# A change to a kernel

A Trainium2 kernel in Tile. Each change is traced through the code before it is run; then its result is given, and at the end why.

## The inputs

From the reference program:

~~~python
kernel_name = 'mk_metaformer_d2_conv_nchw256_4e482f'
~~~

The reference program's inputs, by name, type and shape:

~~~text
x: float32 [4, 256, 64, 64]
L0_conv_w_off: float32 [27, 256, 3, 3]
L0_conv_b_off: float32 [27]
L0_conv_w_conv: float32 [256, 256, 3, 3]
L0_ffn_U_i: float32 [256, 256]
L0_ffn_V_i: float32 [256, 256]
L0_ffn_b_i: float32 [256]
L0_ffn_U_f: float32 [256, 256]
L0_ffn_V_f: float32 [256, 256]
L0_ffn_b_f: float32 [256]
L0_ffn_U_c: float32 [256, 256]
L0_ffn_V_c: float32 [256, 256]
L0_ffn_b_c: float32 [256]
L0_ffn_U_o: float32 [256, 256]
L0_ffn_V_o: float32 [256, 256]
L0_ffn_b_o: float32 [256]
L1_conv_w: float32 [256, 3]
L1_conv_gamma: float32 [256]
L1_conv_beta: float32 [256]
L1_conv_running_mean: float32 [256]
L1_conv_running_var: float32 [256]
L1_ffn_U_i: float32 [256, 256]
L1_ffn_V_i: float32 [256, 256]
L1_ffn_b_i: float32 [256]
L1_ffn_U_f: float32 [256, 256]
L1_ffn_V_f: float32 [256, 256]
L1_ffn_b_f: float32 [256]
L1_ffn_U_c: float32 [256, 256]
L1_ffn_V_c: float32 [256, 256]
L1_ffn_b_c: float32 [256]
L1_ffn_U_o: float32 [256, 256]
L1_ffn_V_o: float32 [256, 256]
L1_ffn_b_o: float32 [256]
~~~

## The kernel

This version passes the check below. Parts that the changes do not touch are left out, as marked.

~~~python
from contextlib import ExitStack
import numpy as np
import concourse.bass as bass
import concourse.tile as tile
from concourse import bass_isa, mybir
from concourse._compat import with_exitstack
from concourse.bass import ds
from concourse.masks import make_identity
F32 = mybir.dt.float32
I32 = mybir.dt.int32
AF = mybir.ActivationFunctionType
ALU = mybir.AluOpType
AX = mybir.AxisListType
PSUM = bass.MemoryType.PSUM
DRAM = bass.MemoryType.DRAM
P = 128
B, C, H, W = 4, 256, 64, 64
T = H * W
NC = C // P
K = 9
NOM = 27
R = H // 2
# ... lines 23 to 28 stand in the diff
TOL = 2e-6
def inv_sqrt(nc, pool, v, n):
    y = pool.tile([P, n], F32, name="nwy", tag=f"nwy{n}")
    t = pool.tile([P, n], F32, name="nwt", tag=f"nwt{n}")
    nc.vector.tensor_scalar(y.bitcast(I32), v.bitcast(I32), -0.5, float(0x5F3759DF), ALU.mult, ALU.add)
# ... lines 34 to 38 left out
def row_stats(nc, pool, xs, eps, out=None):
    n = sum(x.shape[1] for x in xs)
    st = pool.tile([P, n, 6], F32, name="st", tag=f"st{n}")
    i = 0
    for x in xs:
        for j in range(x.shape[1]):
            nc.vector.bn_stats(st[:, i], x[:, j])
            i += 1
    return norm_of(nc, pool, st, eps, out)
def norm_of(nc, pool, st, eps, out=None):
# ... lines 49 to 52 left out
    low = pool.tile([P, n], F32, name="low", tag=f"low{n}")
# ... lines 54 to 57 left out
    nc.vector.scalar_tensor_tensor(v, d, C / 4.0, v, ALU.mult, ALU.add)
    nc.vector.tensor_scalar(v, v, 1.0 / C, eps, ALU.mult, ALU.add)
    rs = inv_sqrt(nc, pool, v, n)
    nc.vector.scalar_tensor_tensor(low, s, -0.5, rs, ALU.mult, ALU.mult)
    if out is not None:
        nc.vector.tensor_scalar(out[0], s, 0.5, None, ALU.mult)
        nc.vector.tensor_copy(out[1], rs)
# ... lines 65 to 78 stand in the diff
    def borders():
        zero = vp.tile([P, 2 * C], F32, name="zero", tag="vt", bufs=3)
        nc.vector.memset(zero, 0.0)
        for i in range(B):
            tab = tabs[i]
            nc.sync.dma_start(tab[0], zero[:TY])
            nc.sync.dma_start(tab[TX - 1], zero[:TY])
            nc.sync.dma_start(tab[1, :, 0:C], zero[:TY, 0:C])
            nc.sync.dma_start(tab[TX - 2, :, C:], zero[:TY, C:])
            for y in (0, 1, TY - 2, TY - 1):
# ... lines 89 to 96 stand in the diff
        xt = cm_p.tile([P, 2, NC, P], F32, name="xc", tag="cm")
# ... lines 98 to 104 stand in the diff
                    zp[:, e],
                    xt[:, e, k],
                    woff[:, k],
                    start=(e + k == 0),
                    stop=(e + k == NC),
                    skip_group_check=True,
                )
        nc.scalar.copy(z, zp)
    def offsets(c0, z, lo, hi):
        n = z.shape[2]
        todo = []
# ... lines 116 to 125 left out
        last = {t[0]: i for i, t in enumerate(todo)}
# ... lines 127 to 163 left out
        over = whole.bitcast(F32)
# ... lines 165 to 200 left out
    N = len(groups)
    tiles_of, norms = {}, {}
    def load(g, engine):
        if g < N:
            c, n = groups[g][2:]
            tiles_of[g] = [gp.tile([P, n, C], F32, name="xb", tag="square") for _ in range(2)]
            for e, x in enumerate(tiles_of[g]):
                engine.dma_start(x, x_in[:, e * W + c : e * W + c + n])
    def stats(g):
        if g < N:
            xs, n = tiles_of[g], groups[g][3]
            rs, low = row_stats(nc, sm, xs, 1e-6)
            norms[g] = [(x[:, j], rs, low, e * n + j) for j in range(n) for e, x in enumerate(xs)]
    def norm(g, n):
        for x, rs, low, j in norms[g][:n]:
# ... lines 216 to 221 left out
    nc.sync.dma_start(first, grid[1])
    borders()
    stats(0)
    stats(1)
    norm(0, 2)
    xt = turned(*(x[:, 0] for x in tiles_of[0]))
    summed, sampled, ready = None, [], []
# ... lines 229 to 235 stand in the diff
                norm(g + 1, -(-2 * groups[g + 1][3] // n))
            now = xt
            if nxt is not None:
                xt = turned(*(x[:, (j + 1) % n] for x in nxt))
            taps(z[:, :, j], now)
            if j == 0 and summed is not None:
                ready += offsets(*summed)
        summed = (c, z, lo, hi)
# ... lines 244 to 247 left out
        for o, w in sampled:
            keep(o, w)
        sampled = [(o, samples(o, om.pop(o))) for o in ready]
        ready = []
    nc.sync.dma_start(wconv, w_conv)
    for o, w in sampled:
# ... lines 254 to 342 stand in the diff
    def __call__(self, ins):
        i = ins.ins
        if i.engine in self.last:
            self.tc.add_manual_dep(
                i,
                self.last[i.engine],
# ... lines 349 to 351 left out
        self.last[i.engine] = i.name
class Ordered:
    class Engine:
        def __init__(self, engine, after):
            self.engine, self.after = engine, after
        def __getattr__(self, name):
            op = getattr(self.engine, name)
            def told(*args, **kw):
                ins = op(*args, **kw)
                self.after(ins)
                return ins
            return told
    def __init__(self, nc, after):
        self.nc = nc
        for e in ("tensor", "vector", "scalar", "gpsimd", "sync"):
            setattr(self, e, Ordered.Engine(getattr(nc, e), after))
    def __getattr__(self, name):
        return getattr(self.nc, name)
def lstm_weights(nc, pool, U, V, bias, tag="", late=lambda ins: None):
    Us = pool.tile([P, NC, 3, C], F32, name=f"Us{tag}")
    Vs = pool.tile([P, NC, 3, C], F32, name=f"Vs{tag}")
    bs = pool.tile([P, 3, NC], F32, name=f"bs{tag}")
    for g in range(3):
        late(nc.sync.dma_start(Us[:, :, g, :], U[g].rearrange("(k p) m -> p k m", p=P)))
        late(nc.sync.dma_start(Vs[:, :, g, :], V[g].rearrange("(k p) m -> p k m", p=P)))
        with nc.allow_non_contiguous_dma(reason="256 numbers"):
            late(nc.sync.dma_start(bs[:, g, :], bias[g].rearrange("(m p) -> p m", p=P)))
# ... lines 379 to 386 stand in the diff
                    nc.tensor.matmul(
                        G[g][:, m],
                        Us[:, k, g, m * P : (m + 1) * P],
                        x[:, k],
                        start=(g == gs[0] and m == 0 and k == 0),
# ... lines 392 to 399 stand in the diff
                    nc.tensor.matmul(
                        G[g][:, m],
                        Vs[:, k, g, m * P : (m + 1) * P],
                        h[:, k],
                        start=False,
                        stop=(g == gs[-1] and m == NC - 1 and k == NC - 1),
                        skip_group_check=True,
                    )
def update(nc, pool, shape, G, bs, h, cell, out):
    tg = pool.tile(shape, F32, name="tg", tag="tg")
    ti = pool.tile(shape, F32, name="ti", tag="ti")
    to = pool.tile(shape, F32, name="to", tag="to")
    hc = pool.tile(shape, F32, name="hc", tag="hc")
    th = pool.tile(shape, F32, name="th", tag="th")
    nc.vector.tensor_mul(hc, h, cell)
    for t, g, f in ((tg, 2, AF.Tanh), (ti, 0, AF.Sigmoid)):
        for m in range(NC):
            nc.scalar.activation(t[:, m], G[g][:, m], f, bias=bs[:, g, m : m + 1])
    nc.vector.tensor_mul(tg, tg, ti)
    nc.vector.tensor_add(cell, hc, tg)
    for m in range(NC):
        nc.scalar.activation(to[:, m], G[1][:, m], AF.Sigmoid, bias=bs[:, 1, m : m + 1])
    nc.scalar.activation(th, cell, AF.Tanh)
    nc.vector.tensor_mul(out, to, th)
def segments(x):
# ... lines 425 to 431 stand in the diff
def shift(nc, to, guess):
# ... lines 433 to 511 stand in the diff
        nc.vector.tensor_sub(d, end, guess)
        nc.vector.tensor_mul(d, d, d)
        ok = st.tile([P, NC, P], F32, name="ok", tag="th")
        nc.vector.tensor_scalar(
            segments(ok)[:, :, :, 0 : R - 1],
            segments(d)[:, :, :, 0 : R - 1],
            TOL * TOL,
            None,
            ALU.is_le,
            ALU.add,
            accum_out=cnt[:, i : i + 1],
        )
def gated_lstm(tc, pools, const, weights, src, dst, cnt, gate):
# ... lines 525 to 534 stand in the diff
            t0 = ORDER[b * NB]
            nc.sync.dma_start(ring[:, b % 3], src[:, t0 : t0 + NB])
    def store(b):
        t0 = ORDER[b * NB]
        nc.sync.dma_start(dst[:, t0 : t0 + NB], ring[:, b % 3])
    sts, normal, turned, cms = {}, {}, {}, {}
    def gated(b, j):
        if b >= NBATCH:
            return
# ... lines 544 to 552 stand in the diff
            normal[b] = norm_of(nc, sm, sts.pop(b), 1e-5)
    def norm(b, p):
        if b < NBATCH:
            xn = yp.tile([P, 2, C], F32, name="xn", tag="xn")
            for i in range(2):
                normalize(nc, xn[:, i], ring[:, b % 3, 2 * p + i], *normal[b], 2 * p + i)
            turned[b, p] = xn
# ... lines 560 to 566 stand in the diff
            turned[b, p] = pt
    def keep(b, p):
        if b < NBATCH:
# ... lines 570 to 576 stand in the diff
            del cms[b, j // 2]
        return G
    cell = st.tile(shape, F32, name="cell", tag="cell")
    cguess = st.tile(shape, F32, name="cguess", tag="cguess")
    hguess = st.tile(shape, F32, name="hguess", tag="hguess")
    h = st.tile(shape, F32, name="h", tag="h", bufs=3)
    hc = st.tile(shape, F32, name="hc", tag="hc")
# ... lines 584 to 595 left out
    G, c, last = project_step(0), cguess, None
    def put(b, j, out):
        ht = ps_ms.tile([P, C], F32, name="ht", tag="ms")
# ... lines 599 to 628 left out
    for n in range(N):
        b, j = divmod(n, NB)
        recur(nc, G, Vs, h)
        tg, ti, to, th = (st.tile(shape, F32, name=t, tag=t) for t in ("tg", "ti", "to", "th"))
# ... lines 633 to 646 left out
        if n + 1 < N:
            hc = st.tile(shape, F32, name="hc", tag="hc")
            nc.vector.tensor_mul(hc, h, c)
            G = project_step(n + 1)
# ... lines 651 to 657 left out
        last = (b, j, out) if n >= WARM else None
        spare(b, j)
    put(*last)
    store(last[0])
    count_held(nc, st, cnt, ((h, hguess), (cell, cguess)))
class Gate:
    def __init__(self, tc, pools, const, params):
# ... lines 665 to 671 stand in the diff
        self.sum = kp.tile([B, 2, C], F32, name="gsum", tag="gsum")
        nc.vector.memset(self.sum, 0.0)
# ... lines 674 to 701 stand in the diff
    def gates(self):
        nc = self.tc.nc
        ident = self.const[0]
        sm, ps_ms, wk, gp = (self.pools[n] for n in ("small", "misc", "median", "square"))
        ws, scale, rmean, beta = self.params
# ... lines 707 to 711 left out
        mx = wk.tile([P, C], F32, name="mx", tag="mx")
        nc.vector.tensor_max(mx, self.mx[:, 0], self.mx[:, 1])
        pm = ps_ms.tile([P, NC, P], F32, name="pm", tag="ms")
        for k in range(NC):
            nc.tensor.transpose(pm[:, k], mx[:, k * P : (k + 1) * P], ident)
# ... lines 717 to 723 stand in the diff
        me = u[:, :, :, 0]
        nc.vector.tensor_scalar(me, pq[:, 0].rearrange("p k i -> p i k"), 1.0 / T, None, ALU.mult)
        va = wk.tile([P, B * NC], F32, name="va", tag="va")
        va3 = va.rearrange("p (i k) -> p i k", i=B)
        nc.vector.scalar_tensor_tensor(va3, me, float(T), me, ALU.mult, ALU.mult)
        nc.vector.tensor_sub(va3, pq[:, 1].rearrange("p k i -> p i k"), va3)
        nc.vector.tensor_scalar(va, va, 1.0 / (T - 1.0), 1e-30, ALU.mult, ALU.max)
# ... lines 731 to 745 left out
        for n, place in enumerate((P * NU // 2 - 1, P * NU // 2)):
# ... lines 747 to 770 left out
        gt = wk.tile([P, B, NC], F32, name="gt", tag="gt")
        nc.scalar.activation(gt, z, AF.Sigmoid)
        G2 = wk.tile([P, NC, P], F32, name="G2", tag="G2")
        pg = ps_ms.tile([P, C], F32, name="gp", tag="ms")
        for k in range(NC):
            nc.vector.tensor_copy(
                G2[:, k].rearrange("p (i r) -> p i r", i=B), gt[:, :, k : k + 1].to_broadcast([P, B, R])
            )
# ... lines 779 to 785 stand in the diff
def channel_mean(nc, out, mean_w, x):
    for k in range(NC):
        nc.tensor.matmul(out, mean_w, x[:, k], start=(k == 0), stop=(k == NC - 1))
def over_chunks(ap):
    a = ap.unsqueeze(1)
    return a.to_broadcast([a.shape[0], NC, *a.shape[2:]])
def project_all(nc, G, Us, x):
    for g in GATES:
        for m in range(NC):
            for k in range(NC):
                nc.tensor.matmul(
# ... lines 797 to 801 left out
                    skip_group_check=True,
# ... lines 803 to 815 left out
def lstm_in_order(tc, X, const, U, V, bias):
    nc = tc.nc
    _, mean_w, _, eps5 = const
    shape = [P, NC, B]
    with ExitStack() as ctx:
        wp = ctx.enter_context(tc.tile_pool(name="ow", bufs=1))
        wk = ctx.enter_context(tc.tile_pool(name="ok", bufs=2))
        st = ctx.enter_context(tc.tile_pool(name="os", bufs=3))
        ps_g = ctx.enter_context(tc.tile_pool(name="op_g", bufs=1, space=PSUM))
        ps_s = ctx.enter_context(tc.tile_pool(name="op_s", bufs=2, space=PSUM))
        Us, Vs, bs = lstm_weights(nc, wp, U, V, bias)
        hist = wp.tile([P, NC, B, W + 1], F32, name="hist")
        cell = wp.tile(shape, F32, name="ocell")
# ... lines 829 to 835 left out
            mean = ps_s.tile([P, B, W], F32, name="mean", tag="st")
            channel_mean(nc, mean, mean_w, d)
            nc.vector.tensor_sub(d, d, over_chunks(mean))
            sq = wk.tile([P, NC, B, W], F32, name="sq", tag="sq")
# ... lines 840 to 854 left out
def channel_gate(tc, X, const, w, gamma, beta, mean, var):
    nc = tc.nc
    _, mean_w, eps6, eps5 = const
    NB = 512
    NU = NC * 3
    BIG = 3.0e38
    with ExitStack() as ctx:
        wp = ctx.enter_context(tc.tile_pool(name="gw", bufs=1))
        dram = ctx.enter_context(tc.tile_pool(name="gd", bufs=2, space=DRAM))
        yp = ctx.enter_context(tc.tile_pool(name="gy", bufs=1))
        wk = ctx.enter_context(tc.tile_pool(name="gk", bufs=2))
        ps = ctx.enter_context(tc.tile_pool(name="gp", bufs=4, space=PSUM))
# ... lines 867 to 873 left out
        scale = wp.tile([P, NC], F32, name="scale")
# ... lines 875 to 885 left out
                sq = wk.tile([P, NC, NB], F32, name="sq", tag="sq")
# ... lines 887 to 937 left out
            gate = wk.tile([P, NC], F32, name="gate", tag="gate")
# ... lines 939 to 945 left out
        cp = ctx.enter_context(tc.tile_pool(name="oc", bufs=1))
        X = cp.tile([P, NC, B, T], F32, name="X")
        ident = cp.tile([P, P], F32, name="oident")
# ... lines 949 to 955 left out
        const = (ident, mean_w, eps6, eps5)
# ... lines 957 to 988 left out
def metaformer_kernel(ctx: ExitStack, tc: tile.TileContext, a: dict, out: bass.AP):
    nc = tc.nc
    fp = ctx.enter_context(tc.tile_pool(name="flag", bufs=1))
    dr = ctx.enter_context(tc.tile_pool(name="dram", bufs=1, space=DRAM))
    cnt = fp.tile([P, 2, 2], F32, name="cnt")
    x1 = dr.tile([P, NTILE, C], F32, name="x1d")
    x2 = dr.tile([P, NTILE, C], F32, name="x2d")
    ffn = [[[a[f"L{layer}_ffn_{kind}_{g}"] for g in "ioc"] for kind in "UVb"] for layer in range(2)]
    gate = [a[f"L1_conv_{n}"] for n in ("w", "gamma", "beta", "running_mean", "running_var")]
    with ExitStack() as main:
        def pool(name, bufs, space=None):
            kw = {} if space is None else {"space": space}
            return main.enter_context(tc.tile_pool(name=name, bufs=bufs, **kw))
        cp = pool("const", 1)
        pools = {
            "chunk": pool("chunk", 2),
# ... lines 1005 to 1011 stand in the diff
            "keep": pool("keep", 1),
# ... lines 1013 to 1021 stand in the diff
        make_identity(nc, ident)
        from_above = cp.tile([P, P], F32, name="from_above")
        nc.vector.tensor_copy(from_above[:, 1:], ident[:, : P - 1])
        nc.vector.memset(from_above.rearrange("p (i r) -> p i r", i=B)[:, :, 0:1], 0.0)
        from_below = cp.tile([P, P], F32, name="from_below")
# ... lines 1027 to 1033 stand in the diff
        nc.sync.dma_start(woff, a["w_off"].rearrange("(n p) k o -> p n (k o)", p=P))
        ones = cp.tile([1, P], F32, name="ones")
        nc.vector.memset(ones, 1.0)
        brow = cp.tile([1, 2 * OC, NOM], F32, name="brow")
        nc.sync.dma_start(
            brow, a["b_off"].rearrange("(a b o) -> a b o", a=1, b=1).to_broadcast([1, 2 * OC, NOM])
        )
# ... lines 1041 to 1047 stand in the diff
        vec = []
        for name, v in zip(("gamma", "beta", "rmean", "rvar"), gate[1:]):
            t = cp.tile([P, NC], F32, name=name)
            with nc.allow_non_contiguous_dma(reason="256 numbers"):
                nc.sync.dma_start(t, v.rearrange("(k p) -> p k", p=P))
            vec.append(t)
        gamma, beta, rmean, rvar = vec
        nc.vector.tensor_scalar(rvar, rvar, 1e-5, None, ALU.add)
# ... lines 1056 to 1062 stand in the diff
    bad = fp.tile([P, 1], F32, name="bad")
    all_held = 4.0 * NC * B * (R - 1)
    nc.vector.tensor_scalar(bad, held, all_held - 0.5, None, ALU.is_lt)
    anybad = fp.tile([P, 1], F32, name="anybad")
    nc.gpsimd.partition_all_reduce(anybad, bad, P, bass_isa.ReduceOp.max)
    flag = fp.tile([P, 1], I32, name="flag")
# ... lines 1069 to 1072 left out
def sampling_grid():
    grid = np.empty((B, R, 2, OC, K, 2), np.float32)
    tap = np.arange(K)
    grid[..., 0] = np.arange(OC)[:, None] - 1 + tap // 3
    grid[..., 1] = (2 * np.arange(R)[:, None] + np.arange(2))[:, :, None, None] - 1 + tap % 3
    first = (np.repeat(np.arange(B), R)[:, None] * NENT + 2 * TY + 2) * 2 * C
# ... lines 1079 to 1108 left out
~~~

## The check

Each version is built for the chip and then run in the instruction-level simulator with its race detector on. The run must end, and the outputs must be finite and agree with the reference within bounds. A version can fail by a data race, a semaphore race, a deadlock, NaN or inf, wrong values, a read of memory that it has not written, or a refusal by the build. The simulator fills memory that was never written with NaN and refuses most reads of bytes that still belong to an earlier tile. Tile gives a tile its slot at its first write; tiles of one tag take their slots in the order in which the code first writes them, while other ready work may be reordered; a deadlock over slots is found when the kernel is built.

## Change 1, to the kernel above

~~~diff
--- before.py
+++ after.py
@@ -23,6 +23,7 @@
 NTILE = 2 * W
 OC = 8
 NB = 8
+RING = 40
 TX, TY = W + 3, H + 4
 NENT = TX * TY
 WARM = 16
@@ -65,14 +66,15 @@
     return rs, low
 def normalize(nc, out, x, rs, low, j, f=AF.Identity):
     nc.scalar.activation(out, x, f, scale=rs[:, j : j + 1], bias=low[:, j : j + 1])
-def deform_conv(tc, pools, const, wts_, x_in, table, x1):
+def prepare(tc, pools, const, wts_, x_in, table):
     after = pools["after"]
     nc = Ordered(tc.nc, after)
     ident, from_above, from_below = const
     woff, ones, brow, wconv, w_conv, grid = wts_
-    stp, gp, vp, ps_tr, ps_ac, ps_ms, ps_a, sm, xr_p, cm_p = (
-        pools[n] for n in ("chunk", "square", "v", "tr", "acc", "misc", "ga", "small", "res", "cm")
+    stp, gp, vp, ps_tr, ps_ac, ps_ms, sm, cm_p = (
+        pools[n] for n in ("chunk", "square", "v", "tr", "acc", "misc", "small", "cm")
     )
+    ring = pools["ring"].rearrange("p n c -> p (n c)")
     tabs = table.rearrange("(i x y) c -> i x y c", i=B, y=TY)
     gr = sm.tile([P, 2, OC, 2 * K], F32, name="gr", tag="gr", bufs=1)
     first = sm.tile([P, 1], F32, name="first", tag="first", bufs=1)
@@ -89,8 +91,10 @@
                 nc.sync.dma_start(tab[1 : TX - 1, y, :], zero[: TX - 2])
     plan = pools["dram"].tile([NTILE // OC, P, 5, OC, K], F32, name="plan")
     om = {}
+    count = []
     def turned(even, odd):
-        pt = ps_ms.tile([P, 2, NC, P], F32, name="pt", tag="ms")
+        pt = ps_ms.tile([P, 2, NC, P], F32, name="pt", tag=("ms", "ys")[len(count) % 2])
+        count.append(0)
         for e, x in enumerate((even, odd)):
             for k in range(NC):
                 nc.tensor.transpose(pt[:, e, k], x[:, k * P : (k + 1) * P], ident)
@@ -98,7 +102,7 @@
         nc.scalar.copy(xt, pt)
         return xt
     def taps(z, xt):
-        zp = ps_a.tile([P, 2, K * NOM], F32, name="zp", tag="ga")
+        zp = ps_ac.tile([P, 2, K * NOM], F32, name="zp", tag="acc")
         for e in range(2):
             for k in range(NC):
                 nc.tensor.matmul(
@@ -229,7 +233,7 @@
     for g, (lo, hi, c, n) in enumerate(groups):
         load(g + 3, nc.gpsimd)
         stats(g + 2)
-        z = stp.tile([P, 2, n, K * NOM], F32, name="z", tag="z")
+        z = ring[:, g % 2 * NB * C :][:, : 2 * n * K * NOM].rearrange("p (e j t) -> p e j t", e=2, j=n)
         for j in range(n):
             nxt = tiles_of[g] if j + 1 < n else tiles_of.get(g + 1)
             if g + 1 < N:
@@ -254,89 +258,7 @@
         keep(o, w)
     for o in offsets(*summed):
         keep(o, samples(o, om.pop(o)))
-    nc = tc.nc
-    tiles = [*range(NTILE - WARM, NTILE), *range(NTILE - WARM)]
-    chunk = {}
-    def plan_of(c):
-        if c not in chunk:
-            chunk[c] = stp.tile([P, 5, OC, K], F32, name=f"used{c}", tag="used", bufs=3)
-            nc.sync.dma_start(chunk[c], plan[c])
-        return chunk[c]
-    def gather(n):
-        r = {"units": [], "sq": [], "w": [], "v": []}
-        for i in range(2):
-            t, kk = divmod(2 * n + i, K)
-            r["units"].append((tiles[t], kk))
-        for i, (t, kk) in enumerate(r["units"]):
-            c, o = divmod(t, OC)
-            w = plan_of(c)
-            nxt = (2 * n + i) // K + OC
-            if nxt < NTILE:
-                plan_of(tiles[nxt] // OC)
-            sq = gp.tile([P, 4 * C], F32, name="square", tag="square")
-            after(
-                nc.gpsimd.indirect_dma_start(
-                    out=sq,
-                    out_offset=None,
-                    in_=pools["numbers"](table),
-                    in_offset=bass.IndirectOffsetOnAxis(ap=w[:, 4, o, kk : kk + 1].bitcast(I32), axis=0),
-                )
-            )
-            r["sq"].append(sq)
-            r["w"].append([w[:, q, o, kk : kk + 1] for q in range(4)])
-        return r
-    def scale(r):
-        for i in range(2):
-            v = vp.tile([P, C], F32, name="v", tag="v", bufs=6)
-            after(nc.scalar.activation(v, r["sq"][i][:, 0:C], AF.Copy, scale=r["w"][i][0]))
-            r["v"].append(v)
-    def combine(r):
-        for q in range(1, 4):
-            for v, sq, w in zip(r["v"], r["sq"], r["w"]):
-                after(
-                    nc.vector.scalar_tensor_tensor(v, sq[:, q * C : (q + 1) * C], w[q], v, ALU.mult, ALU.add)
-                )
-    def turn(r):
-        tr = ps_tr.tile([P, 2, NC, P], F32, name="tr", tag="tr")
-        for i in range(2):
-            for k in range(NC):
-                after(nc.tensor.transpose(tr[:, i, k], r["v"][i][:, k * P : (k + 1) * P], ident))
-        r["vt"] = vp.tile([P, 2, NC, P], F32, name="vt", tag="vt", bufs=3)
-        after(nc.scalar.copy(r["vt"], tr))
-    acc = {}
-    def convolve(r):
-        for i, (t, kk) in enumerate(r["units"]):
-            tp, j = divmod(t, 2)
-            if (j, kk) == (0, 0):
-                xr = xr_p.tile([P, 2, C], F32, name=f"xr{tp}", tag="xr")
-                nc.sync.dma_start(xr, x_in[:, t : t + 2])
-                acc[tp] = xr, ps_ac.tile([P, 2, C], F32, name=f"acc{tp}", tag="acc")
-            for k in range(NC):
-                after(
-                    nc.tensor.matmul(
-                        acc[tp][1][:, j],
-                        r["vt"][:, i, k],
-                        wconv[:, k, kk, :],
-                        start=((j, kk, k) == (0, 0, 0)),
-                        stop=(kk == K - 1 and k == NC - 1),
-                        skip_group_check=True,
-                    )
-                )
-            if (j, kk) == (1, K - 1):
-                xr, a = acc.pop(tp)
-                after(nc.vector.tensor_add(xr, xr, a))
-                nc.sync.dma_start(x1[:, t - 1 : t + 1], xr)
-    N = NTILE * K // 2
-    r = {}
-    for n in range(N + 2):
-        if n < N:
-            r[n] = gather(n)
-            scale(r[n])
-        if 0 <= n - 1 < N:
-            combine(r[n - 1])
-            turn(r[n - 1])
-        if n - 2 >= 0:
-            convolve(r.pop(n - 2))
+    return plan
 class InOrder:
     def __init__(self, tc):
         self.tc, self.last = tc, {}
@@ -379,8 +301,8 @@
     return Us, Vs, bs
 GATES = (2, 0, 1)
 SHARED = ((2, 0), (1,))
-def project(nc, G, Us, x):
-    for gs in SHARED:
+def project(nc, G, Us, x, shared=SHARED):
+    for gs in shared:
         for g in gs:
             for m in range(NC):
                 for k in range(NC):
@@ -392,8 +314,8 @@
                         stop=False,
                         skip_group_check=True,
                     )
-def recur(nc, G, Vs, h):
-    for gs in SHARED:
+def recur(nc, G, Vs, h, shared=SHARED):
+    for gs in shared:
         for g in gs:
             for m in range(NC):
                 for k in range(NC):
@@ -425,7 +347,8 @@
     return x.rearrange("p k (i r) -> p k i r", i=B)
 ORDER = [*range(NTILE - WARM, NTILE), *range(NTILE)]
 def gate_banks(ps_a, ps_b):
-    ga = ps_a.tile([P, 2, NC, P], F32, name="ga", tag="ga")
+    pool, tag = ps_a
+    ga = pool.tile([P, 2, NC, P], F32, name="ga", tag=tag)
     pool, tag = ps_b
     gb = pool.tile([P, NC, P], F32, name="gb", tag=tag)
     return {2: ga[:, 0], 0: ga[:, 1], 1: gb}
@@ -433,79 +356,370 @@
     to, guess = segments(to), segments(guess)
     nc.vector.memset(to[:, :, :, 0:1], 0.0)
     nc.vector.tensor_copy(to[:, :, :, 1:R], guess[:, :, :, 0 : R - 1])
-def lstm(tc, pools, const, weights, src, dst, cnt, stats):
-    nc = tc.nc
+class Spare:
+    def __init__(self):
+        self.todo = {}
+    def give(self, engine, slot, us, do, room=lambda: True):
+        self.todo.setdefault(engine, []).append((slot, us, do, room))
+    def run(self, engine, slot, us):
+        left = self.todo.get(engine, [])
+        n = 0
+        while n < len(left):
+            ready, cost, do, room = left[n]
+            if ready <= slot and room() and (cost <= us + 0.3 or slot - ready > 6):
+                del left[n]
+                us -= cost
+                do(slot)
+            else:
+                n += 1
+    def empty(self):
+        return not any(self.todo.values())
+def sample_and_recur(tc, pools, const, wconv, x_in, table, plan, x1, x2, weights, cnt, gate):
+    nc = Ordered(tc.nc, pools["after"])
     ident = const[0]
     Us, Vs, bs = weights
-    order = ORDER
-    st, cm_p, sm, ps_a, ps_ms, yp = (pools[n] for n in ("state", "cm", "small", "ga", "misc", "y"))
+    stp, gp, vp, ps_tr, ps_ac, ps_ms, ps_a, ps_b, sm, st, cm_p, yp = (
+        pools[n] for n in ("chunk", "square", "v", "tr", "acc", "misc", "ga", "gb", "small", "state", "cm", "y")
+    )
+    ring = pools["ring"]
     shape = [P, NC, P]
-    ring = pools["ring"]
-    def load(b):
-        with tc.high_priority():
-            return load_first(b)
-    def load_first(b):
-        t0 = order[b * NB]
-        x = ring[:, b % 3]
-        nc.sync.dma_start(x, src[:, t0 : t0 + NB])
-        rs, low = row_stats(nc, sm, [x], 1e-5)
-        cms = []
-        for j in range(0, NB, 2):
-            xn = yp.tile([P, 2, C], F32, name="xn", tag="xn")
-            pt = ps_ms.tile([P, 2, NC, P], F32, name="xt", tag="ms")
-            for i in range(2):
-                normalize(nc, xn[:, i], x[:, j + i], rs, low, j + i)
-                for k in range(NC):
-                    nc.tensor.transpose(pt[:, i, k], xn[:, i, k * P : (k + 1) * P], ident)
-            cm = cm_p.tile([P, 2, NC, P], F32, name="cm", tag="cm")
-            nc.scalar.copy(cm, pt)
-            cms += [cm[:, 0], cm[:, 1]]
-        return x, cms
-    cell = st.tile(shape, F32, name="cell", tag="cell")
-    cguess = st.tile(shape, F32, name="cguess", tag="cguess")
-    hguess = st.tile(shape, F32, name="hguess", tag="hguess")
-    zero = st.tile(shape, F32, name="h", tag="h", bufs=3)
-    nc.vector.memset(zero, 0.0)
-    nc.vector.memset(cguess, 0.0)
-    def gates():
-        return gate_banks(ps_a, (pools["gb"], "gb"))
-    batches = {0: load(0)}
-    G = gates()
-    project(nc, G, Us, batches[0][1][0])
-    h, c = zero, cguess
-    for n, t in enumerate(order):
+    spare = Spare()
+    give = spare.give
+    PAIRS = NTILE * K // 2
+    STEPS = len(ORDER)
+    def place(n, k=1):
+        return ring[:, n % RING : n % RING + k]
+    chunk = {}
+    def plan_of(c):
+        if c not in chunk:
+            chunk[c] = stp.tile([P, 5, OC, K], F32, name=f"used{c}", tag="used", bufs=3)
+            nc.sync.dma_start(chunk[c], plan[c])
+        return chunk[c]
+    rounds = {}
+    def gather(n):
+        r = rounds[n] = {"units": [], "sq": [], "w": [], "v": []}
+        for i in range(2):
+            q, kk = divmod(2 * n + i, K)
+            c, o = divmod(ORDER[q], OC)
+            w = plan_of(c)
+            if q + OC < NTILE:
+                plan_of(ORDER[q + OC] // OC)
+            sq = gp.tile([P, 4 * C], F32, name="square", tag="square")
+            nc.gpsimd.indirect_dma_start(
+                out=sq,
+                out_offset=None,
+                in_=pools["numbers"](table),
+                in_offset=bass.IndirectOffsetOnAxis(ap=w[:, 4, o, kk : kk + 1].bitcast(I32), axis=0),
+            )
+            r["units"].append((q, kk))
+            r["sq"].append(sq)
+            r["w"].append([w[:, j, o, kk : kk + 1] for j in range(4)])
+    def scale(n):
+        r = rounds[n]
+        for i in range(2):
+            v = vp.tile([P, C], F32, name="v", tag="v", bufs=6)
+            nc.scalar.activation(v, r["sq"][i][:, 0:C], AF.Copy, scale=r["w"][i][0])
+            r["v"].append(v)
+    def combine(n):
+        r = rounds[n]
+        for q in range(1, 4):
+            for v, sq, w in zip(r["v"], r["sq"], r["w"]):
+                nc.vector.scalar_tensor_tensor(v, sq[:, q * C : (q + 1) * C], w[q], v, ALU.mult, ALU.add)
+    def turn(n):
+        r = rounds[n]
+        r["tr"] = ps_tr.tile([P, 2, NC, P], F32, name="tr", tag="tr")
+        for i in range(2):
+            for k in range(NC):
+                nc.tensor.transpose(r["tr"][:, i, k], r["v"][i][:, k * P : (k + 1) * P], ident)
+    def copy(n):
+        r = rounds[n]
+        r["vt"] = vp.tile([P, 2, NC, P], F32, name="vt", tag="vt", bufs=3)
+        nc.scalar.copy(r["vt"], r["tr"])
+    acc = {}
+    def convolve(n, slot):
+        r = rounds.pop(n)
+        for i, (q, kk) in enumerate(r["units"]):
+            p, j = divmod(q, 2)
+            if (j, kk) == (0, 0):
+                acc[p] = ps_ac.tile([P, 2, C], F32, name=f"acc{p}", tag="acc")
+            for k in range(NC):
+                nc.tensor.matmul(
+                    acc[p][:, j],
+                    r["vt"][:, i, k],
+                    wconv[:, k, kk, :],
+                    start=((j, kk, k) == (0, 0, 0)),
+                    stop=(kk == K - 1 and k == NC - 1),
+                    skip_group_check=True,
+                )
+            if (j, kk) == (1, K - 1):
+                give("DVE", slot + 1, 0.0, lambda s, p=p: sampled(p, s))
+    through = set()
+    def fetch(p):
+        n = 2 * p
+        if n < NTILE:
+            assert n < RING or {n - RING, n - RING + 1} <= through
+            nc.sync.dma_start(place(n, 2), x_in[:, ORDER[n] : ORDER[n] + 2])
+        elif n % NB == 0:
+            assert {*range(n - RING, n - RING + NB)} <= through
+            nc.sync.dma_start(place(n, NB), x1[:, ORDER[n] : ORDER[n] + NB])
+    sts = {}
+    def stat(b):
+        if b not in sts:
+            sts[b] = sm.tile([P, 2 * NB, 6], F32, name="st", tag="stb", bufs=3)
+        return sts[b]
+    def sampled(p, slot):
+        x = place(2 * p, 2)
+        nc.vector.tensor_add(x, x, acc.pop(p))
+        nc.sync.dma_start(x1[:, ORDER[2 * p] : ORDER[2 * p] + 2], x)
+        known(p, slot)
+    def known(p, slot):
+        for n in (2 * p, 2 * p + 1):
+            give("DVE", slot, 0.42, lambda s, n=n: measured(n, s))
+    def measured(n, slot):
         b, j = divmod(n, NB)
-        if j == 0 and (b + 1) * NB < len(order):
-            batches[b + 1] = load(b + 1)
-        if n == WARM:
-            start = st.tile(shape, F32, name="h", tag="h", bufs=3)
-            shift(nc, start, hguess)
-            shift(nc, cell, cguess)
-            h, c = start, cell
-        recur(nc, G, Vs, h)
-        if n + 1 < len(order):
-            Gn = gates()
-            b1, j1 = divmod(n + 1, NB)
-            project(nc, Gn, Us, batches[b1][1][j1])
-        out = hguess if n == WARM - 1 else st.tile(shape, F32, name="h", tag="h", bufs=3)
-        with tc.high_priority():
-            update(nc, st, shape, G, bs, h, c, out)
-        if n >= WARM:
-            x = batches[b][0]
-            first = tc.high_priority()
-            first.__enter__()
-            ht = ps_ms.tile([P, C], F32, name="ht", tag="ms")
+        nc.vector.bn_stats(stat(b)[:, j], place(n)[:, 0])
+        arrived(b, slot)
+    have = {}
+    def arrived(b, slot):
+        have[b] = have.get(b, 0) + 1
+        lo, hi = 0 if b < STEPS // NB else NB, 2 * NB if b >= 4 else NB
+        if have[b] == hi - lo:
+            norms(b, lo, hi, slot)
+    eps = sm.tile([P, 2 * NB], F32, name="epsb", tag="epsb", bufs=1)
+    nc.vector.memset(eps[:, 0:NB], 1e-5)
+    nc.vector.memset(eps[:, NB:], 1e-6)
+    normal = {}
+    def norms(b, lo, hi, slot):
+        full = stat(b)
+        d, v, m, rs, low = (
+            sm.tile([P, 2 * NB], F32, name=n, tag=f"{n}b", bufs=3)[:, lo:hi] for n in ("d", "v", "m", "rs", "low")
+        )
+        a, e = full[:, lo:hi], eps[:, lo:hi]
+        def newton():
+            nc.vector.tensor_mul(d, rs, rs)
+            nc.vector.scalar_tensor_tensor(d, d, -0.5, v, ALU.mult, ALU.mult)
+            nc.vector.scalar_tensor_tensor(rs, d, 1.5, rs, ALU.add, ALU.mult)
+        def first(slot):
+            nc.vector.tensor_sub(d, a[:, :, 1], a[:, :, 4])
+            nc.vector.tensor_add(v, a[:, :, 2], a[:, :, 5])
+            nc.vector.tensor_add(m, a[:, :, 1], a[:, :, 4])
+            nc.vector.tensor_mul(d, d, d)
+            give("DVE", slot, 0.9, second)
+        def second(slot):
+            nc.vector.scalar_tensor_tensor(v, d, C / 4.0, v, ALU.mult, ALU.add)
+            nc.vector.scalar_tensor_tensor(v, v, 1.0 / C, e, ALU.mult, ALU.add)
+            nc.vector.tensor_scalar(
+                rs.bitcast(I32), v.bitcast(I32), -0.5, float(0x5F3759DF), ALU.mult, ALU.add
+            )
+            newton()
+            give("DVE", slot, 0.9, third)
+        def third(slot):
+            newton()
+            newton()
+            give("DVE", slot, 0.4, last)
+        def last(slot):
+            nc.vector.scalar_tensor_tensor(low, m, -0.5, rs, ALU.mult, ALU.mult)
+            if lo < NB:
+                for p in range(NB // 2):
+                    give("ACT", slot + 1 + 7 * p, 0.9, lambda s, p=p: normed(b, p, rs, low, s), room("xn", 2))
+            if hi > NB:
+                y0 = NB - lo
+                at = slice(ORDER[(b - 2) * NB], ORDER[(b - 2) * NB] + hi - NB)
+                nc.vector.tensor_copy(gate.rs[:, at], rs[:, y0:])
+                nc.vector.tensor_copy(gate.low[:, at], low[:, y0:])
+                for p in range((hi - NB) // 2):
+                    give("ACT", slot + 2 + 3 * p, 1.7, lambda s, p=p: styled(b - 2, p, s), room("y", 2))
+        give("DVE", slot, 0.6, first)
+    taken = {"xn": 0, "y": 0, "ms": 0, "ys": 0, "cm": 0}
+    def room(tag, n):
+        return lambda: taken[tag] < n
+    def normed(b, p, rs, low, slot):
+        taken["xn"] += 1
+        xn = yp.tile([P, 2, C], F32, name="xn", tag="xn")
+        n = b * NB + 2 * p
+        for i in range(2):
+            normalize(nc, xn[:, i], place(n + i)[:, 0], rs, low, 2 * p + i)
+        if n < WARM:
+            through.update((n, n + 1))
+        give("PE", slot + 1, 0.44, lambda s: turned(n, xn, s), room("ms", 1))
+    def turned(n, xn, slot):
+        taken["ms"] += 1
+        pt = ps_ms.tile([P, 2, NC, P], F32, name="xt", tag="ms")
+        for i in range(2):
             for k in range(NC):
-                nc.tensor.transpose(ht[:, k * P : (k + 1) * P], out[:, k], ident)
-            nc.vector.tensor_add(x[:, j], x[:, j], ht)
+                nc.tensor.transpose(pt[:, i, k], xn[:, i, k * P : (k + 1) * P], ident)
+        taken["xn"] -= 1
+        give("ACT", slot + 1, 0.6, lambda s: kept(n, pt), room("cm", 6))
+    cms = {}
+    def kept(n, pt):
+        taken["cm"] += 1
+        cms[n] = cm_p.tile([P, 2, NC, P], F32, name="cm", tag="cm")
+        nc.scalar.copy(cms[n], pt)
+        taken["ms"] -= 1
+    def styled(b, p, slot):
+        taken["y"] += 1
+        n = b * NB + 2 * p
+        y = yp.tile([P, 2, C], F32, name="y", tag="y")
+        y2 = yp.tile([P, 2, C], F32, name="y2", tag="y2")
+        for i in range(2):
+            t = ORDER[n + i]
+            for q, f in ((y, AF.Identity), (y2, AF.Square)):
+                normalize(nc, q[:, i], place(n + i)[:, 0], gate.rs, gate.low, t, f)
+        through.update((n, n + 1))
+        give("PE", slot + 1, 1.88, lambda s: summed(b, p, y, y2, s))
+    ys = {}
+    def summed(b, p, y, y2, slot):
+        if p == 0:
+            ys[b] = ps_ms.tile([B, 2, C], F32, name="ys", tag="ys")
+        for i in range(2):
+            for q, t in enumerate((y, y2)):
+                nc.tensor.matmul(
+                    ys[b][:, q],
+                    gate.own,
+                    t[:, i],
+                    start=(p + i + q == 0),
+                    stop=(p == NB // 2 - 1 and i + q == 2),
+                    skip_group_check=True,
+                )
+        give("DVE", slot, 0.75, lambda s: highest(b, p, y, s))
+    def highest(b, p, y, slot):
+        nc.vector.tensor_max(gate.mx, gate.mx, y)
+        taken["y"] -= 1
+        if p == NB // 2 - 1:
+            give("DVE", slot + 1, 0.6, lambda s: nc.vector.tensor_add(gate.sum, gate.sum, ys.pop(b)))
+    def step_slot(n):
+        return START + (9 * n) // 2
+    START = 52
+    state = {}
+    def begin():
+        state["cell"] = st.tile(shape, F32, name="cell", tag="cell")
+        state["cguess"] = st.tile(shape, F32, name="cguess", tag="cguess")
+        state["hguess"] = st.tile(shape, F32, name="hguess", tag="hguess")
+        state["h"] = st.tile(shape, F32, name="h", tag="h", bufs=3)
+        state["hc"] = st.tile(shape, F32, name="hc", tag="hc")
+        state["c"] = state["cguess"]
+        for t in ("h", "cguess", "hc"):
+            nc.vector.memset(state[t], 0.0)
+    G = {}
+    def project_part(n, gs):
+        cm = cms[n - n % 2][:, n % 2]
+        if gs == SHARED[0]:
+            ga = ps_a.tile([P, 2, NC, P], F32, name="ga", tag="ga")
+            G[n] = {gs[0]: ga[:, 0], gs[1]: ga[:, 1]}
+        else:
+            G[n][gs[0]] = ps_b.tile([P, NC, P], F32, name="gb", tag="gb")
+        project(nc, G[n], Us, cm, (gs,))
+        if gs == SHARED[1] and n % 2:
+            del cms[n - 1]
+            taken["cm"] -= 1
+    def gates_of(n, gs):
+        for g, f in gs:
+            name = {2: "tg", 0: "ti", 1: "to"}[g]
+            state[name] = st.tile(shape, F32, name=name, tag=name)
+            for m in range(NC):
+                nc.scalar.activation(state[name][:, m], G[n][g][:, m], f, bias=bs[:, g, m : m + 1])
+    def added(n, slot):
+        h = state.pop(("h", n))
+        taken["ms"] += 1
+        ht = ps_ms.tile([P, C], F32, name="ht", tag="ms")
+        for k in range(NC):
+            nc.tensor.transpose(ht[:, k * P : (k + 1) * P], h[:, k], ident)
+        def add(slot):
+            x = place(n)[:, 0]
+            nc.vector.tensor_add(x, x, ht)
+            taken["ms"] -= 1
+            b, j = divmod(n, NB)
             if j == NB - 1:
-                t0 = t - NB + 1
-                nc.sync.dma_start(dst[:, t0 : t0 + NB], x)
-                stats(t0, x)
-                del batches[b]
-            first.__exit__(None, None, None)
-        G, h = Gn, out
-    count_held(nc, st, cnt, ((h, hguess), (cell, cguess)))
+                t0 = ORDER[n] - NB + 1
+                nc.sync.dma_start(x2[:, t0 : t0 + NB], place(b * NB, NB))
+            nc.vector.bn_stats(stat(b + 2)[:, NB + j], x)
+            arrived(b + 2, slot)
+        give("DVE", slot + 1, 0.84, add)
+    def core(s, engine):
+        us = 0.0
+        for n in sorted({max(0, (2 * (s - START - d)) // 9 + e) for d in range(5) for e in (0, 1)}):
+            if n >= STEPS:
+                continue
+            at = s - step_slot(n)
+            if engine == "PE":
+                if n == 0 and at in (-2, -1):
+                    project_part(0, SHARED[at + 2])
+                    us += 1.8 if at == -2 else 0.9
+                if at == 0:
+                    recur(nc, G[n], Vs, state["h"], (SHARED[0],))
+                    us += 1.8
+                if at == 1:
+                    recur(nc, G[n], Vs, state["h"], (SHARED[1],))
+                    us += 0.9
+                if at in (2, 3) and n + 1 < STEPS:
+                    project_part(n + 1, SHARED[at - 2])
+                    us += 1.8 if at == 2 else 0.9
+                if at == 3 and n >= WARM:
+                    give("PE", s, 0.22, lambda slot, n=n: added(n, slot), room("ms", 1))
+            if engine == "ACT":
+                if at == 1:
+                    gates_of(n, ((2, AF.Tanh), (0, AF.Sigmoid)))
+                    us += 1.0
+                if at == 2:
+                    gates_of(n, ((1, AF.Sigmoid),))
+                    state["th"] = st.tile(shape, F32, name="th", tag="th")
+                    nc.scalar.activation(state["th"], state["c"], AF.Tanh)
+                    us += 0.9
+            if engine == "DVE":
+                if at == 1:
+                    nc.vector.tensor_mul(state["tg"], state["tg"], state["ti"])
+                    nc.vector.tensor_add(state["c"], state["hc"], state["tg"])
+                    us += 0.86
+                if at == 2:
+                    h = state["hguess"] if n == WARM - 1 else st.tile(shape, F32, name="h", tag="h", bufs=3)
+                    nc.vector.tensor_mul(h, state["to"], state["th"])
+                    if n >= WARM:
+                        state["h", n] = h
+                    if n == WARM - 1:
+                        h = st.tile(shape, F32, name="h", tag="h", bufs=3)
+                        shift(nc, h, state["hguess"])
+                        shift(nc, state["cell"], state["cguess"])
+                        state["c"] = state["cell"]
+                    state["h"] = h
+                    if n + 1 < STEPS:
+                        state["hc"] = st.tile(shape, F32, name="hc", tag="hc")
+                        nc.vector.tensor_mul(state["hc"], h, state["c"])
+                    us += 0.86
+        return us
+    begin()
+    for p in range(2):
+        fetch(p)
+    for n in range(4):
+        gather(n)
+    scale(0)
+    s = 0
+    while s <= step_slot(STEPS) or not spare.empty():
+        over = s >= PAIRS + 4
+        if s % 9 == 0 and s // 9 + 2 <= STEPS // 2 - 1:
+            p = s // 9 + 2
+            fetch(p)
+            if p >= NTILE // 2:
+                give("DVE", s + 12, 0.0, lambda slot, p=p: known(p, slot))
+        if 0 <= s - 2 < PAIRS:
+            copy(s - 2)
+        us = core(s, "ACT")
+        if s + 1 < PAIRS:
+            scale(s + 1)
+        spare.run("ACT", s, (9.0 if over else 1.7) - us)
+        if s < PAIRS:
+            combine(s)
+        us = core(s, "DVE")
+        spare.run("DVE", s, (9.0 if over else 1.1) - us)
+        if 0 <= s - 3 < PAIRS:
+            convolve(s - 3, s)
+        us = core(s, "PE")
+        spare.run("PE", s, (9.0 if over else 1.9) - us)
+        if 0 <= s - 1 < PAIRS:
+            turn(s - 1)
+        if s + 4 < PAIRS:
+            gather(s + 4)
+        s += 1
+    count_held(nc, st, cnt, ((state["h"], state["hguess"]), (state["cell"], state["cguess"])))
 def count_held(nc, st, cnt, pairs):
     for i, (end, guess) in enumerate(pairs):
         d = st.tile([P, NC, P], F32, name="dif", tag="hc")
@@ -525,10 +739,10 @@
     nc = Ordered(tc.nc, InOrder(tc))
     ident = const[0]
     Us, Vs, bs = weights
-    mean, rs_y, gb = gate
-    st, cm_p, sm, ps_a, ps_ms, yp = (pools[n] for n in ("state", "cm", "small", "ga", "misc", "y"))
+    rs_y, low_y, gb = gate
+    st, cm_p, sm, ps_ms, yp = (pools[n] for n in ("state", "cm", "small", "misc", "y"))
     shape = [P, NC, P]
-    ring = pools["ring"]
+    ring = pools["ring"][:, 0 : 3 * NB].rearrange("p (b j) c -> p b j c", b=3)
     N, NBATCH = len(ORDER), len(ORDER) // NB
     def load(b):
         if b < NBATCH:
@@ -544,9 +758,10 @@
         t, x = ORDER[b * NB] + j, ring[:, b % 3, j]
         if j == 0:
             sts[b] = sm.tile([P, NB, 6], F32, name="st", tag=f"st{NB}")
-        d = yp.tile([P, C], F32, name="d", tag="gd")
-        nc.vector.scalar_tensor_tensor(d, x, mean[:, t : t + 1], gb, ALU.subtract, ALU.mult)
-        nc.vector.scalar_tensor_tensor(x, d, rs_y[:, t : t + 1], x, ALU.mult, ALU.add)
+        d = yp.tile([P, C], F32, name="d", tag="y")
+        normalize(nc, d, x, rs_y, low_y, t)
+        nc.vector.tensor_mul(d, d, gb)
+        nc.vector.tensor_add(x, x, d)
         nc.vector.bn_stats(sts[b][:, j], x)
     def norms(b):
         if b < NBATCH:
@@ -560,7 +775,7 @@
     def turn(b, p):
         if b < NBATCH:
             xn = turned.pop((b, p))
-            pt = ps_ms.tile([P, 2, NC, P], F32, name="xt", tag="ms")
+            pt = ps_ms.tile([P, 2, NC, P], F32, name="xt", tag="ys")
             for i in range(2):
                 for k in range(NC):
                     nc.tensor.transpose(pt[:, i, k], xn[:, i, k * P : (k + 1) * P], ident)
@@ -570,7 +785,7 @@
             cms[b, p] = cm_p.tile([P, 2, NC, P], F32, name="cm", tag="cm")
             nc.scalar.copy(cms[b, p], turned.pop((b, p)))
     def project_step(n):
-        G = gate_banks(ps_a, (pools["tr"], "tr"))
+        G = gate_banks((pools["acc"], "acc"), (pools["tr"], "tr"))
         b, j = divmod(n, NB)
         project(nc, G, Us, cms[b, j // 2][:, j % 2])
         if j % 2:
@@ -665,7 +880,7 @@
         self.tc, self.pools, self.const, self.params = tc, pools, const, params
         kp = pools["keep"]
         nc = tc.nc
-        self.mean = kp.tile([P, NTILE], F32, name="gmean", tag="gmean")
+        self.low = kp.tile([P, NTILE], F32, name="glow", tag="glow")
         self.rs = kp.tile([P, NTILE], F32, name="grs", tag="grs")
         self.mx = kp.tile([P, 2, C], F32, name="gmx", tag="gmx")
         nc.vector.memset(self.mx, -3.0e38)
@@ -674,28 +889,6 @@
         self.own = kp.tile([P, B], F32, name="own", tag="own")
         ident = const[0]
         nc.vector.tensor_reduce(self.own, ident.rearrange("p (i r) -> p i r", i=B), AX.X, ALU.add)
-    def stats(self, t0, x):
-        nc = self.tc.nc
-        sm, ps_ms, yp = (self.pools[n] for n in ("small", "misc", "y"))
-        at = slice(t0, t0 + NB)
-        rs, low = row_stats(nc, sm, [x], 1e-6, out=(self.mean[:, at], self.rs[:, at]))
-        ps = ps_ms.tile([B, 2, C], F32, name="ys", tag="ms")
-        for j in range(0, NB, 2):
-            y = yp.tile([P, 2, C], F32, name="y", tag="xn")
-            y2 = yp.tile([P, 2, C], F32, name="y2", tag="y2", bufs=1)
-            for i in range(2):
-                for q, (t, f) in enumerate(((y, AF.Identity), (y2, AF.Square))):
-                    normalize(nc, t[:, i], x[:, j + i], rs, low, j + i, f)
-                    nc.tensor.matmul(
-                        ps[:, q],
-                        self.own,
-                        t[:, i],
-                        start=(j + i == 0 and q == 0),
-                        stop=(j + i == NB - 1 and q == 1),
-                        skip_group_check=True,
-                    )
-            nc.vector.tensor_max(self.mx, self.mx, y)
-        nc.vector.tensor_add(self.sum, self.sum, ps)
     def finish(self):
         with self.tc.high_priority():
             return self.gates()
@@ -717,7 +910,7 @@
         nc.vector.tensor_reduce(
             u[:, :, :, 1].rearrange("p i k -> p k i"), pm.rearrange("p k (i r) -> p k i r", i=B), AX.X, ALU.max
         )
-        pq = ps_ms.tile([P, 2, NC, B], F32, name="pq", tag="ms")
+        pq = ps_ms.tile([P, 2, NC, B], F32, name="pq", tag="ys")
         for q in range(2):
             for k in range(NC):
                 nc.tensor.transpose(pq[:, q, k], self.sum[:, q, k * P : (k + 1) * P], ident[:B, :B])
@@ -779,7 +972,7 @@
             nc.tensor.matmul(pg[:, k * P : (k + 1) * P], G2[:, k], ident, start=True, stop=True)
         gb = self.pools["keep"].tile([P, C], F32, name="gb", tag="gb")
         nc.vector.tensor_copy(gb, pg)
-        return self.mean, self.rs, gb
+        return self.rs, self.low, gb
 def rstd(nc, out, var, eps):
     nc.scalar.activation(out, var, AF.Sqrt, bias=eps)
     nc.vector.reciprocal(out, out)
@@ -1005,7 +1198,6 @@
             "square": pool("square", 8),
             "v": pool("v", 4),
             "small": pool("small", 2),
-            "res": pool("res", 3),
             "state": pool("state", 1),
             "cm": pool("cm", 6),
             "y": pool("y", 2),
@@ -1013,9 +1205,9 @@
             "median": pool("median", 1),
             "dram": dr,
             "tr": pool("tr", 2, PSUM),
-            "acc": pool("acc", 1, PSUM),
-            "misc": pool("misc", 2, PSUM),
-            "ga": pool("ga", 2, PSUM),
+            "acc": pool("acc", 2, PSUM),
+            "misc": pool("misc", 1, PSUM),
+            "ga": pool("ga", 1, PSUM),
             "gb": pool("gb", 1, PSUM),
         }
         ident = cp.tile([P, P], F32, name="ident")
@@ -1027,7 +1219,7 @@
         nc.vector.tensor_copy(from_below[:, : P - 1], ident[:, 1:])
         nc.vector.memset(from_below.rearrange("p (i r) -> p i r", i=B)[:, :, R - 1 : R], 0.0)
         const = (ident, from_above, from_below)
-        pools["ring"] = cp.tile([P, 3, NB, C], F32, name="ring")
+        pools["ring"] = cp.tile([P, RING, C], F32, name="ring")
         pools["numbers"] = lambda table: table.rearrange("e (c a) -> (e c) a", a=1)
         pools["after"] = InOrder(tc)
         woff = cp.tile([P, NC, K * NOM], F32, name="woff")
@@ -1041,7 +1233,7 @@
         wconv = cp.tile([P, NC, K, C], F32, name="wconv")
         table = dr.tile([B * NENT, 2 * C], F32, name="table")
         w_conv = a["w_conv"].rearrange("(n p) k o -> p n k o", p=P)
-        deform_conv(tc, pools, const, (woff, ones, brow, wconv, w_conv, (a["grid"], a["first"])), a["x"], table, x1)
+        plan = prepare(tc, pools, const, (woff, ones, brow, wconv, w_conv, (a["grid"], a["first"])), a["x"], table)
         weights = [lstm_weights(nc, cp, *ffn[n], tag=n, late=pools["after"]) for n in range(2)]
         ws = cp.tile([P, NC, 3], F32, name="ws")
         nc.sync.dma_start(ws, gate[0].rearrange("(k p) u -> p k u", p=P))
@@ -1056,7 +1248,9 @@
         scale = cp.tile([P, NC], F32, name="scale")
         nc.vector.tensor_mul(scale, gamma, inv_sqrt(nc, pools["small"], rvar, NC))
         gt = Gate(tc, pools, const, (ws, scale, rmean, beta))
-        lstm(tc, pools, const, weights[0], x1, x2, cnt[:, 0], gt.stats)
+        sample_and_recur(
+            tc, pools, const, wconv, a["x"], table, plan, x1, x2, weights[0], cnt[:, 0], gt
+        )
         gated_lstm(tc, pools, const, weights[1], x2, out, cnt[:, 1], gt.finish())
     held = fp.tile([P, 1], F32, name="held")
     nc.vector.tensor_reduce(held, cnt.rearrange("p l i -> p (l i)"), AX.X, ALU.add)
~~~

### Trace

1. Hunks in order.
- `RING = 40` is added.
- `deform_conv` becomes `prepare`. `pt` alternates PSUM tags `ms`/`ys`, `zp` moves from `ga` to `acc`, and `z` moves from the chunk pool into a slice of `ring`. The sampling loop leaves and `plan` is returned.
- `project`/`recur` take a `shared` list, and `gate_banks` takes a (pool, tag) pair.
- `lstm` is replaced by `Spare` and `sample_and_recur`, with tags `stb`, `db..lowb`, `epsb`, `xn`, `y`, `y2`, `ms`, `ys`, `ga`, `gb`, `h`, `hc`.
- `gated_lstm` views the first 24 ring places, uses `low_y`, puts `xt` on `ys`, and takes gates from `acc` and `tr`.
- `Gate` keeps `low` instead of `mean`, loses `stats`, and puts `pq` on `ys`.
- Pools: `res` is gone, `acc` 2, `misc` 1, `ga` 1. `ring` is `[P, 40, C]`.

2. PSUM space. `tr` 2, `acc` 2, `misc` 1 for each of `ms` and `ys`, `ga` 1, `gb` 1: eight tiles of at most 2 KiB. The Trainium skill gives 8 banks of 2 KiB per partition, so the sum is exactly full.

3. SBUF. `ring` grows by 16384 B, `res` returns 3 x 2048 = 6144, and `y` grows from 8192 to 12288. New small tiles are 3 x 384 + 15 x 64 + 64 = 2176. `z` returns 2 x (2n x 243 x 4), which at n = 4 is 15552. Net is about +1 KB. The whole total cannot be formed from the printed lines.

4. `z` in the ring. `ring[:, g % 2 * NB * C :]` starts at 0 or 2048 floats, and the length is 2 x n x 243. Does it overlap the other half? At n = 4 it is 1944 and fits; at n = 8 it would not. The group sizes are left out. `xb` `[P, n, C]` shares tag `square` with `[P, 4 * C]`, which is consistent with n = 4. The verdict does not rest on an unseen larger n.

5. Engine order. `Ordered` chains every instruction per engine in written order, so a deadlock needs a tile whose slot is demanded before its predecessor's last access is written. Sampling tiles:
- `square`, 8: `gather(s + 4)` is written after `combine(s)`, so four rounds of two are live.
- `v`, 6: `scale(s + 1)` needs round s-2, turned in slot s-1.
- `tr`, 2: `copy(s - 2)` precedes `turn(s - 1)`.
- `vt`, 3: `copy(s - 2)` needs round s-5, convolved long before.
- `acc`, 2: pair p is added one slot after its last matmul; pair p+2 starts about nine slots later.
No cycle arises among them.

6. Recurrence, step n at `START + (9 * n) // 2`: slots 52, 56, 61, 65. PE `recur` part one is at 0, part two at 1. ACT reads `ga` at 1 and `gb` at 2. `project_part(n + 1)` rewrites `ga` at 2 and `gb` at 3, after those readers. DVE forms `c` at 1 from the `hc` written at 2 of the previous step (memset in `begin` for n = 0), and `h` at 2. The next `recur` is at 4 or 5. For n = 0 the projections run at slots 50 and 51.

7. Switch at n = 15: `h` is `hguess`, then a shifted `h` and shifted `cell` are written before `hc`. `added` is given only from n = 16. `cell` and `hguess` are written before any read.

8. Ring reuse. Fetch of tile n runs at slot 4.5n - 18. At n = 40 it needs 0 and 1 in `through`; `normed` marks them near slot 47, the fetch is at 162. In general `styled` of m = n - 40 lies near 36b + 118 + 3p against a fetch at 36b + 162 + 9p. At p = 64, n = 128, `place(128, 8)` is 8..15, tiles 112..119, needing 88..95, styled near 519 with the fetch at 558. At p = 68 the places are 16..23. All slices stay inside 40 and the asserts hold.

9. x1 re-read: `sampled` stores tiles 112..127 to `x1` near the start, and the reload reads the same DRAM tile, an ordering Tile tracks. `known` for p = 64 onward runs at fetch + 12, and for the later pairs of a batch later still, so the load is written first.

10. Is `cms[8b]` written before `project_part(8b)` asks for it? Otherwise a KeyError stops the build. Middle batch: the last sample's convolve is at slot 36b + 38, `sampled` at +39. Step 8b-3 starts at +38, so DVE has 0.24 left at +39 and +40: one `measured` each (0.42 <= 0.54). `first` runs at +41, `second` at +42, `add` takes +43, +44 and +45 are full, `third` and `last` run at +46. `normed` p = 0 is ready at +47 with ACT free. `turned` is at +48 with 1.0 us left, and `ms` is free because the `add` of step 8b-2 ran at +47. `kept` is at +49 with 0.8 left. `project_part(8b, SHARED[0])` falls at +49 too, being position 2 of step 8b-1, and the ACT section precedes PE. It closes with no slot to spare. Competing `highest` work of the previous batch should end near +33.

11. Later pairs of a middle batch: `normed` follows at +7p while steps need a pair every nine slots, so `cm` stays well under 6. Batches 0 to 2 see fewer `add` tasks. Batches 16 and 17 are measured by 633, ahead of steps 128 (628, batch 16 measured by 597) and 136 (664).

12. Stat counting: `have[b]` needs 8 for b < 4, 16 for 4..17, 8 for 18 and 19. `added` of batch b feeds `stat(b + 2)`, starting at 4, so counts match. `stat(b)` lives from about 36b - 16 to 36b + 46, at most two live of 3. Only slices `lo:hi` that were written are read; `eps` is filled by both memsets.

13. `ms` has one buffer shared by `xt` and `ht`; `taken["ms"]` admits one and drops it when the reader is written. `ys[b]`: `summed` p = 0 starts the bank once; the Trainium skill says a start clears bits of the whole bank, and later columns then overwrite, so q = 1 is right. It is drained well before the next batch, 36 slots later.

14. Values: `low = -0.5 * m * rs` gives x*rs + low, so `gated` forms gb*(x - mean)*rs as before. Three Newton rounds suffice for fp32. `gates` returns `rs, low, gb`, unpacked in that order.

15. `gated_lstm` has `ht` on `ms` and `xt` on `ys`, one buffer each. The order of `turn`/`keep` inside `spare` is left out, as are parts of `gates` and `offsets`, where other `ms` users may stand; nothing printed holds two at once.

16. Weighing: no fault is found. The riskiest access is `cms[n - n % 2]` in `project_part`, closed by `kept` running in the ACT section of the same slot. The remaining doubt is the one-buffer `ms`/`ys` tags in unseen lines and that zero margin. The forecast is a pass.

Verdict before the run: it passes the check (chance of passing: 71 in 100).

### Result

The version passed the check. It also gave the right result on a Trainium2 chip.

## Why change 1 passed

A near version read memory that it had not written, or went out of bounds:

~~~text
RuntimeError: Attempt to read data for sbuf tensor m_4028 (id: 531) accessed memory that's uninitialized
~~~

From that version to this one (the hunks that bear on the fault; 2 others are left out):

~~~diff
--- before.py
+++ after.py
@@ -495,10 +500,11 @@
             nc.vector.scalar_tensor_tensor(d, d, -0.5, v, ALU.mult, ALU.mult)
             nc.vector.scalar_tensor_tensor(rs, d, 1.5, rs, ALU.add, ALU.mult)
-        def first():
+        def first(slot):
             nc.vector.tensor_sub(d, a[:, :, 1], a[:, :, 4])
             nc.vector.tensor_add(v, a[:, :, 2], a[:, :, 5])
             nc.vector.tensor_add(m, a[:, :, 1], a[:, :, 4])
             nc.vector.tensor_mul(d, d, d)
-        def second():
+            give("DVE", slot, 0.9, second)
+        def second(slot):
             nc.vector.scalar_tensor_tensor(v, d, C / 4.0, v, ALU.mult, ALU.add)
             nc.vector.scalar_tensor_tensor(v, v, 1.0 / C, e, ALU.mult, ALU.add)
@@ -507,7 +513,9 @@
             )
             newton()
-        def third():
+            give("DVE", slot, 0.9, third)
+        def third(slot):
             newton()
             newton()
+            give("DVE", slot, 0.4, last)
         def last(slot):
             nc.vector.scalar_tensor_tensor(low, m, -0.5, rs, ALU.mult, ALU.mult)
@@ -522,8 +530,5 @@
                 for p in range((hi - NB) // 2):
                     give("ACT", slot + 2 + 3 * p, 1.7, lambda s, p=p: styled(b - 2, p, s), room("y", 2))
-        give("DVE", slot, 0.6, lambda s: first())
-        give("DVE", slot, 0.9, lambda s: second())
-        give("DVE", slot, 0.9, lambda s: third())
-        give("DVE", slot, 0.4, last)
+        give("DVE", slot, 0.6, first)
     taken = {"xn": 0, "y": 0, "ms": 0, "ys": 0, "cm": 0}
     def room(tag, n):
~~~

The easiest break is order inside `Spare.run`. It is no FIFO: an item failing `cost <= us + 0.3` is skipped, unless it is more than six slots late, and a later, cheaper one may run.

The near version queued `first` (0.6), `second` (0.9), `third` (0.9) and `last` (0.4) together. Take batch 0 at slot 39, before `START = 52`: the DVE budget is 1.1, the two `measured` calls cost 0.84, and 0.26 is left. With the allowance, 0.56 refuses 0.6 and 0.9 but admits 0.4. So `last` is issued first and reads `m`, which only `first` writes. The message names exactly such a tile, `m_4028`, as uninitialized; that this batch raised it is likely, as the message names no instruction.

In the passing version `norms` queues only `first`, and each stage gives the next: `give("DVE", slot, 0.9, second)`, then `third`, then `give("DVE", slot, 0.4, last)`. A stage cannot be in the list before its inputs are written. For batch 0 this puts `first` at 40, `second` at 41, `third` and `last` at 42.

The rule comes from the code, with the message as evidence. Tile orders accesses by the written program, so it cannot repair a read written before its write.

The trace in hindsight. Step 8's "near slot 47" is loose: in batch 0 `last` at 42 lets `normed` mark tiles 0 and 1 at 43, still far before the fetch at 162. Step 10 comes nearest: it runs `first`, `second`, `third` and `last` in the right order for a middle batch, and its slots recount correctly up to `project_part` at +49. It does not say that the chained `give` calls enforce that order, nor that `Spare.run` may skip ahead, so the main risk was passed without its closing line. Step 12's counts of 8, 16 and 8 are right. Steps 3, 4 and 15 rested on left-out lines (space total, group sizes, possible other `ms` users), and the +33 in step 10 was an estimate. The pass settles those doubts for this version: it built, and neither the zero margin nor the single-buffer tags failed.

To carry over. When a change hands stages of one computation to a work list that may skip items by cost, check that a cheap later stage cannot be issued before the stage that writes its inputs. Run the list with the smallest leftover budget as well as a typical one.
